# Decayed linear attention with gating, then a top-two mixture-of-experts feed-forward layer

A Trainium2 kernel in raw Bass, and a series of changes to it. Each change is traced through the code, then its result is given.

The kernel handles 4096 tokens as 32 tiles of 128 rows: each tile is loaded into the four-slot `x_ring`, normalised into `xn`, projected, attended with a decayed running state, gated, written to `out`, and routed to two of eight experts through a slot table in DRAM. A second loop then visits the experts, gathers their rows, applies two weight matrices and adds the scaled results back into `out`. Most matrix products split each operand into a high and a low part and accumulate three passes in PSUM. SP issues plain loads and stores, gpsimd issues the indirect transfers and some arithmetic, and the scalar, vector and tensor engines do the rest, each in its own instruction stream. Only counting semaphores order these streams: DMAs add 16 and compute instructions add 1, and the helpers `wait` and `Steps` place many of the waits, beside direct `wait_ge` calls.

## The inputs

The reference program's inputs, by name, type and shape:

~~~text
L0_attn_x: float32 [4, 1024, 512]
L0_attn_log_decay: float32 [16]
L0_attn_Wq: float32 [512, 512]
L0_attn_Wk: float32 [512, 512]
L0_attn_Wv: float32 [512, 512]
L0_attn_Wo: float32 [512, 512]
L0_attn_Wg1: float32 [512, 32]
L0_attn_Wg2: float32 [32, 512]
L0_attn_norm_w: float32 [512]
L0_ffn_Wg: float32 [512, 8]
L0_ffn_w1: float32 [8, 512, 2048]
L0_ffn_w2: float32 [8, 2048, 512]
~~~

## The kernel

This version passes the check below. Parts that the changes do not touch are left out, as marked.

~~~python
from contextlib import ExitStack
import concourse.bass as bass
import numpy as np
from concourse import mybir
F32 = mybir.dt.float32
F32R = mybir.dt.float32r
I32 = mybir.dt.int32
U32 = mybir.dt.uint32
ALU = mybir.AluOpType
ACT = mybir.ActivationFunctionType
AX = mybir.AxisListType
P = 128
BATCH, SEQ, D = 4, 1024, 512
TOKENS = BATCH * SEQ
TILES = TOKENS // P
CHUNKS = SEQ // P
DT = D // P
HEADS, HD = 16, 32
HPG = P // HD
GROUPS = HEADS // HPG
EPS = 1e-5
EXPERTS, TOP, FF = 8, 2, 2048
CAP = -(-5 * TOKENS * TOP // (4 * EXPERTS))
SLOT_TILES = CAP // P
FT = FF // P
FPC = 4
FCHUNKS = FT // FPC
BLOCKS = [4, 3, 3]
STARTS = [0, 4, 7]
REC = 2 + EXPERTS
PAD_ROWS = max(BLOCKS) * P
DROPPED = 2 * EXPERTS * CAP
UNITS = 8
UNITS_PER_EXPERT = 2 * FT
WEIGHT_UNITS = 4 * DT
def build(nc, x, log_decay, wq, wk, wv, wo, wg1, wg2, norm_w, w_route, w1, w2, out):
    assert sum(BLOCKS) * P == CAP and CAP % P == 0
    xn_dram = nc.dram_tensor("xn_rows", (TOKENS, D), F32, kind="Internal").ap()
    table = nc.dram_tensor("slot_table", (EXPERTS * CAP, REC), F32, kind="Internal").ap()
    x_rows = x.rearrange("b n d -> (b n) d")
    slots_of = table.rearrange("(e p j) r -> e p j r", e=EXPERTS, j=SLOT_TILES)
    with ExitStack() as ctx:
        attention_only, experts_only = ExitStack(), ExitStack()
        def sb(name, shape, dt=F32, where=ctx):
            return where.enter_context(nc.sbuf_tensor(name, shape, dt))
        def sem(name):
            return ctx.enter_context(nc.semaphore(name))
# ... lines 48 to 50 left out
        def ffn_chunk(c, where):
            for name, parts in (("w1_hi", w1_hi), ("w1_lo", w1_lo), ("w2_hi", w2_hi), ("w2_lo", w2_lo)):
                parts[c] = sb(f"{name}{c}", [P, FPC, D], F32R, where)
# ... lines 54 to 62 left out
        def asb(name, shape, dt=F32):
            return sb(name, shape, dt, attention_only)
        WSET = ("q", "k", "v", "o")
# ... lines 66 to 89 left out
        minus_half = asb("minus_half", [P, HEADS])
        x_ring = asb("x_ring", [P, 4, D])
        stats = asb("stats", [P, 6])
        moments = asb("moments", [P, 2])
# ... lines 94 to 121 left out
        ranked = asb("ranked", [P, 8])
        rank_no = asb("rank_no", [P, 8], U32)
        chosen_no = asb("chosen_no", [P, TOP])
        chosen = asb("chosen", [P, TOP, EXPERTS])
        takes = asb("takes", [P, EXPERTS])
        taken = asb("taken", [P, EXPERTS])
        place_of = asb("place_of", [P, EXPERTS])
        place_sel = asb("place_sel", [P, TOP, EXPERTS])
        place = asb("place", [P, TOP])
        over = asb("over", [P, TOP])
        slot_f = asb("slot_f", [P, TOP])
        slot_no = asb("slot_no", [P, TOP], I32)
        record = asb("record", [P, TOP, REC])
        attention_only.close()
        def esb(name, shape, dt=F32):
            return sb(name, shape, dt, experts_only)
        for c in range(1, FCHUNKS):
            ffn_chunk(c, experts_only)
        xT_hi = [esb(f"xT_hi{j}", [P, DT, n * P], F32R) for j, n in enumerate(BLOCKS)]
        xT_lo = [esb(f"xT_lo{j}", [P, DT, n * P], F32R) for j, n in enumerate(BLOCKS)]
        h_hi = [esb(f"h_hi{i}", [P, max(BLOCKS) * P], F32R) for i in range(2)]
        h_lo = [esb(f"h_lo{i}", [P, max(BLOCKS) * P], F32R) for i in range(2)]
        y = esb("y", [P, max(BLOCKS), D])
        experts_only.close()
        banks = [ctx.enter_context(nc.psum_tensor(f"bank{i}", [P, D], F32)) for i in range(8)]
        proj, tp, sc, o_bank, u_bank = banks[0:2], banks[2:4], banks[4:6], banks[6], banks[7]
        y_bank, xt_bank, h_bank = [banks[0], banks[1], banks[6], banks[7]], banks[2:4], banks[4:6]
        names = """waits_passed small_loaded consts_made tables_made tables_masked decay_made carry_zero
            x_loaded xn_ready xn_stored xnT_made xnT_hi_made xnT_lo_made var_ready rstd_ready
            q_projected k_projected v_projected g1_projected gate_projected
            q_ready k_ready v_ready g1_hi_made g1_lo_made tanh_ready
            q_turned k_turned qT_ready kT_ready scored masked
            kd_ready state_ready state_decayed inter_done updated attended
            gated_ready squared mean_sq_ready head_scale_ready normed_ready
            normed_turned oT_hi_made oT_lo_made out_projected y_ready out_stored
            logits_read takes_ready counted counts_read slots_ready routed
            attn_w_hi attn_w_lo small_hi small_lo
            table_init pads_init dve_step act_step
            rec_loaded gather_rows_ready add_rows_ready exp_ready
            x_turned xT_hi_made xT_lo_made h_done h_hi_ready h_lo_ready
            ffn_hi ffn_lo y_done y_by_act y_by_dve""".split()
        S = {n: sem(n) for n in names}
        x_early = [sem(f"x_loaded_early{i}") for i in range(2)]
        raw_loaded = [sem(f"raw_loaded{i}") for i in range(UNITS)]
        x_gathered = [sem(f"x_gathered{i}") for i in range(2)]
        y_added = [sem(f"y_added{i}") for i in range(max(BLOCKS))]
        block = ctx.enter_context(nc.Block())
        def snap(eng, v):
            return v if isinstance(v, int) else eng.snap(v)
        def wait(eng, *pairs, plain=False):
            for s, v in [(s, snap(eng, v)) for s, v in pairs]:
                eng.wait_ge(s if not isinstance(s, str) else S[s], v)
            if plain or eng in (nc.sync, nc.gpsimd):
                eng.sem_inc(S["waits_passed"], 1)
        class Steps:
            def __init__(self, eng, name):
                self.eng, self.sem, self.base, self.n = eng, S[name], 0, 0
            def begin(self, base):
                self.base, self.n = base, 0
            def __call__(self, instruction):
                instruction.then_inc(self.sem, 1)
                self.n += 1
                wait(self.eng, (self.sem, self.base + self.n), plain=True)
        STEPS_BEFORE, STEPS_TILE, STEPS_AHEAD, STEPS_NORM = 3, 0, 9, 1
        def tiles_loop(eng, body):
            with eng.Fori(0, BATCH - 1) as b:
                body.start_batch()
                with eng.Fori(0, CHUNKS) as c:
                    body(b * CHUNKS + c, b * (CHUNKS + 1) + c + 1, True, True)
            body.start_batch()
            first = (BATCH - 1) * CHUNKS
            with eng.Fori(0, CHUNKS - 2) as c:
                body(c + first, c + first + BATCH, True, True)
            for t in (TILES - 2, TILES - 1):
                body(t, t + BATCH, t < TILES - 1, False)
        def experts_loop(eng, body):
            with eng.Fori(0, EXPERTS - 1) as e:
                body(e, True)
            body(EXPERTS - 1, False)
        TURN_AT = {4: [6, 9, 12, FT - 1], 3: [8, 12, FT - 1]}
        def turns(j, follows):
            if j == len(BLOCKS) - 1 and not follows:
                return {}
            nj = (j + 1) % len(BLOCKS)
            return {f: (i, nj) for i, f in enumerate(TURN_AT[BLOCKS[nj]])}
        def split_units(j, f, follows):
            if j == 0 and f < 8:
                return [(0, 8 + 3 * f + i) for i in range(3)]
            if j == len(BLOCKS) - 1 and follows and 5 <= f < 13:
                return [(1, f - 5)]
            return []
        def unit_parts(u):
            c, i = u // 8, u % 8
            hi, lo = (w1_hi, w1_lo) if i < FPC else (w2_hi, w2_lo)
            return hi[c][:, i % FPC, :], lo[c][:, i % FPC, :]
        def unit_source(e, u):
            c, i = u // 8, u % 8
            if i < FPC:
                rows = w1.rearrange("e (t p) f -> (e t) p f", p=P)
                return rows[bass.ds(e * DT + i, 1), :, c * D:(c + 1) * D]
            rows = w2.rearrange("e (t p) d -> (e t) p d", p=P)
            return rows[bass.ds(e * FT + c * FPC + i % FPC, 1), :, :]
        @block.sync
        def _(sp):
            for t, arrived in enumerate((*x_early, S["x_loaded"])):
                sp.dma_start(x_ring[:, t, :], x_rows[t * P:(t + 1) * P, :]).then_inc(arrived, 16)
            sp.dma_start(small_raw[:, :, 0:HD], wg1.rearrange("(t p) n -> p t n", p=P)).then_inc(S["small_loaded"], 16)
            sp.dma_start(small_raw[:, :, HD:], w_route.rearrange("(t p) n -> p t n", p=P)).then_inc(S["small_loaded"], 16)
            sp.dma_start(g2_raw[:, :], wg2).then_inc(S["small_loaded"], 16)
            sp.dma_start(norm_col[:, :], norm_w.rearrange("(t p) -> p t", p=P),
                         allow_slow_non_contiguous=True).then_inc(S["small_loaded"], 16)
            sp.dma_start(ld_row[:, :], log_decay.partition_broadcast(P)).then_inc(S["small_loaded"], 16)
            ld_groups = log_decay.rearrange("(g h) -> h g", h=HPG)
            for h in range(HPG):
                sp.dma_start(ld_col[h * HD:(h + 1) * HD, :],
                             ld_groups[h, :].partition_broadcast(HD),
                             allow_slow_non_contiguous=True).then_inc(S["small_loaded"], 16)
            def store_xn(n):
                row = snap(sp, n * P)
                wait(sp, ("xn_ready", n + 1))
                sp.dma_start(xn_dram[bass.ds(row, P), :], xn[:, :]).then_inc(S["xn_stored"], 16)
            for u in range(WEIGHT_UNITS):
                if u == UNITS:
                    store_xn(0)
                w = (wq, wk, wv, wo)[u // DT]
                if u >= UNITS:
                    sp.wait_ge(S["attn_w_lo"], u - UNITS + 1)
                sp.dma_start(raw[:, u % UNITS, :], w[u % DT * P:(u % DT + 1) * P, :]).then_inc(raw_loaded[u % UNITS], 16)
            for u in range(UNITS):
                sp.wait_ge(S["attn_w_lo"], WEIGHT_UNITS - UNITS + u + 1)
                sp.dma_start(raw[:, u:u + 1, :], unit_source(0, u).rearrange("o p n -> p o n")).then_inc(raw_loaded[u], 16)
            store_xn(1)
            def tile(t):
                slot, x_row = snap(sp, (t + 3) & 3), snap(sp, (t + 3) * P)
                wait(sp, ("x_loaded", 16 * t + 16), ("y_ready", t))
                sp.dma_start(x_ring[:, bass.ds(slot, 1), :],
                             x_rows[bass.ds(x_row, P), :].unsqueeze(1)).then_inc(S["x_loaded"], 16)
                store_xn(t + 2)
                row = snap(sp, t * P)
                wait(sp, ("y_ready", t + 1))
                sp.dma_start(out[bass.ds(row, P), :], y_attn[:, :]).then_inc(S["out_stored"], 16)
            with sp.Fori(0, TILES - 3) as t:
                tile(t)
            store_xn(TILES - 1)
            for t in range(TILES - 3, TILES):
                sp.wait_ge(S["y_ready"], t + 1)
                sp.dma_start(out[t * P:(t + 1) * P, :], y_attn[:, :]).then_inc(S["out_stored"], 16)
            sp.wait_ge(S["routed"], 16 * TOP * TILES)
            sp.dma_start(slot_rec[:, :, :], slots_of[0]).then_inc(S["rec_loaded"], 16)
            def expert(e, follows):
                def load(de, u):
                    source = unit_source(snap(sp, e + de), u)
                    wait(sp, ("ffn_lo", UNITS_PER_EXPERT * e + UNITS_PER_EXPERT * de + u - UNITS + 1))
                    sp.wait_ge(S["attn_w_lo"], WEIGHT_UNITS)
                    sp.dma_start(raw[:, u % UNITS:u % UNITS + 1, :],
                                 source.rearrange("o p n -> p o n")).then_inc(raw_loaded[u % UNITS], 16)
                for u in range(UNITS, UNITS_PER_EXPERT):
                    load(0, u)
                if follows:
                    for u in range(UNITS):
                        load(1, u)
                    nxt = snap(sp, e + 1)
                    wait(sp, ("add_rows_ready", nxt))
                    sp.wait_ge(S["exp_ready"], 1)
                    sp.dma_start(slot_rec[:, :, :], slots_of[bass.ds(nxt, 1)].rearrange("o p j r -> (o p) j r")
                                 ).then_inc(S["rec_loaded"], 16)
            experts_loop(sp, expert)
            sp.wait_ge(S["out_stored"], 16 * TILES)
            for i, s in enumerate(y_added):
                sp.wait_ge(s, 16 * EXPERTS * sum(n > i for n in BLOCKS))
        @block.gpsimd
        def _(pool):
            g = nc.gpsimd
            made = [0]
            def const(instruction):
                made[0] += 1
                instruction.then_inc(S["consts_made"], 1)
                pool.wait_ge(S["consts_made"], made[0])
            const(g.memset(ident[:, :], 0.0))
            const(g.affine_select(out=ident[:, :], in_=ident[:, :], compare_op=ALU.not_equal, fill=1.0,
# ... lines 302 to 331 left out
            for i in range(PAD_ROWS // P):
                pool.dma_start(out[TOKENS + i * P:TOKENS + (i + 1) * P, :], y_attn[:, :]).then_inc(S["pads_init"], 16)
            pool.wait_ge(S["tables_made"], HEADS)
            g.affine_select(out=intra_decay[:, :, :, :].rearrange("p r g c -> p (r g) c"),
                            in_=intra_decay[:, :, :, :].rearrange("p r g c -> p (r g) c"),
                            compare_op=ALU.is_ge, fill=0.0, base=0, pattern=[[0, HEADS], [1, P]],
                            channel_multiplier=-1).then_inc(S["tables_masked"], 1)
            pool.wait_ge(S["table_init"], 16 * EXPERTS)
            def norm_scale(n):
                wait(pool, ("var_ready", n + 1))
                g.tensor_tensor(rstd[:, :], var_eps[:, :], minus_half[:, 0:1], ALU.pow).then_inc(S["rstd_ready"], 1)
            def route(n):
                for i in range(TOP):
                    wait(pool, ("slots_ready", n + 1))
                    pool.wait_ge(S["table_init"], 16 * EXPERTS)
                    pool.indirect_dma_start(table[:, :], bass.IndirectOffsetOnAxis(ap=slot_no[:, i:i + 1], axis=0),
                                            record[:, i, :], None, bounds_check=EXPERTS * CAP - 1,
                                            oob_is_err=False).then_inc(S["routed"], 16)
            norm_scale(0)
            norm_scale(1)
            route(0)
            def tile(t, n_state, ahead, norms):
                wait(pool, ("k_ready", t + 1))
                pool.wait_ge(S["decay_made"], 1)
                g.tensor_tensor(kd[:, :].rearrange("p (h d) -> p h d", d=HD),
                                k[:, :].rearrange("p (h d) -> p h d", d=HD),
                                k_decay[:, :].unsqueeze(2).to_broadcast([P, HEADS, HD]), ALU.mult).then_inc(S["kd_ready"], 1)
                wait(pool, ("state_ready", n_state))
                g.tensor_tensor(decayed[:, :, :], state[:, :, :],
                                chunk_decay[:, :].unsqueeze(2).to_broadcast([P, GROUPS, P]), ALU.mult).then_inc(S["state_decayed"], 1)
                wait(pool, ("mean_sq_ready", t + 1))
                g.tensor_tensor(head_scale[:, :], mean_sq[:, :], minus_half[:, :], ALU.pow).then_inc(S["head_scale_ready"], 1)
# ... lines 364 to 369 left out
            def gather(e, m0, j):
                for i in range(BLOCKS[j]):
                    jt = STARTS[j] + i
                    if not (isinstance(m0, int) and m0 + jt < 2):
                        wait(pool, ("x_turned", m0 + jt - 1))
                    pool.wait_ge(S["xn_stored"], 16 * TILES)
                    pool.indirect_dma_start(xg[:, jt % 2, :], None, xn_dram[:, :],
                                            bass.IndirectOffsetOnAxis(ap=gather_row[:, jt:jt + 1], axis=0),
                                            bounds_check=TOKENS - 1, oob_is_err=False).then_inc(x_gathered[jt % 2], 16)
            def scatter(e, j):
                uses = e * sum(n > 3 for n in BLOCKS) + (j > 0)
                wait(pool, *[(y_added[i], 16 * (len(BLOCKS) * e + j)) for i in range(3)], (y_added[3], 16 * uses))
                for i in range(BLOCKS[j]):
                    by_act = 6 * e + 2 * j + i // 2 + 1
                    by_dve = 4 * e + (0, 2, 3)[j] + i // 2 + 1
                    wait(pool, ("y_by_dve", by_dve) if i % 2 else ("y_by_act", by_act))
                    pool.wait_ge(S["pads_init"], 16 * (PAD_ROWS // P))
                    jt = STARTS[j] + i
                    pool.indirect_dma_start(out[:, :], bass.IndirectOffsetOnAxis(ap=add_row[:, jt:jt + 1], axis=0),
                                            y[:, i, :], None, compute_op=ALU.add).then_inc(y_added[i], 16)
            pool.wait_ge(S["gather_rows_ready"], 1)
            gather(0, 0, 0)
            pool.wait_ge(S["out_stored"], 16 * TILES)
            def expert(e, follows):
                m0 = SLOT_TILES * e
                gather(e, m0, 1)
                wait(pool, ("add_rows_ready", e + 1))
                scatter(e, 0)
                gather(e, m0, 2)
                scatter(e, 1)
                if follows:
                    wait(pool, ("gather_rows_ready", e + 2))
                    gather(e, m0 + SLOT_TILES, 0)
                scatter(e, 2)
            experts_loop(pool, expert)
        @block.scalar
        def _(act):
            a = nc.scalar
            act.wait_ge(S["small_loaded"], 16 * (5 + HPG))
            act.wait_ge(S["consts_made"], 8)
            act.wait_ge(S["decay_made"], 0) if False else None
            a.activation(k_decay[:, :], ld_row[:, :], ACT.Exp, scale=steps_left[:, 0:1])
            a.activation(chunk_decay[:, :], ld_col[:, :], ACT.Exp, scale=float(P))
            for i in range(GROUPS):
                last = a.activation(q_decay[:, i, :], col_plus1[:, :], ACT.Exp, scale=ld_col[:, i:i + 1])
            last.then_inc(S["decay_made"], 1)
            act.wait_ge(S["dve_step"], 1)
            for h in range(HEADS):
                a.activation(intra_decay[:, h % HPG, h // HPG, :], diff[:, :], ACT.Exp,
                             scale=ld_row[:, h:h + 1]).then_inc(S["tables_made"], 1)
            a.copy(g1_hi[:, :, :], small_raw[:, :, 0:HD]).then_inc(S["small_hi"], 1)
            a.copy(wr_hi[:, :, :], small_raw[:, :, HD:]).then_inc(S["small_hi"], 1)
            a.copy(g2_hi[:, :], g2_raw[:, :]).then_inc(S["small_hi"], 1)
            def xnT_high(n):
                wait(act, ("xnT_made", n + 1))
                a.copy(xnT_hi[:, :, :], tp[0][:, :].rearrange("p (t c) -> p t c", t=DT)).then_inc(S["xnT_hi_made"], 1)
            xnT_high(0)
            for u in range(WEIGHT_UNITS):
# ... lines 428 to 432 left out
                a.activation(w_hi[n][:, t, :], raw[:, u % UNITS, :], ACT.Copy, scale=scale).then_inc(S["attn_w_hi"], 1)
            def silu(n, dest, source, projected, ready):
                wait(act, (projected, n + 1))
                a.activation(dest[:, :], source[:, :], ACT.Silu).then_inc(S[ready], 1)
            def gate_high(n):
                wait(act, ("g1_projected", n + 1))
                a.copy(g1T_hi[:, :], proj[1][0:HD, 0:P]).then_inc(S["g1_hi_made"], 1)
            def gate_tanh(n):
                wait(act, ("gate_projected", n + 1), ("gated_ready", n))
                a.activation(tanh_g[:, :], proj[0][:, :], ACT.Tanh, scale=0.5).then_inc(S["tanh_ready"], 1)
# ... lines 443 to 465 left out
            def split_high(e, u):
                wait(act, (raw_loaded[u % UNITS], 16 * (WEIGHT_UNITS // UNITS + 1) + 16 * FPC * e + 16 * (u // UNITS)))
                a.copy(unit_parts(u)[0], raw[:, u % UNITS, :]).then_inc(S["ffn_hi"], 1)
            for u in range(UNITS):
                split_high(0, u)
            def turned_high(m, j, i):
                wait(act, ("x_turned", m + 1))
                a.copy(xT_hi[j][:, :, i * P:(i + 1) * P],
                       xt_bank[(STARTS[j] + i) % 2][:, :].rearrange("p (t c) -> p t c", t=DT)).then_inc(S["xT_hi_made"], 1)
            for i in range(BLOCKS[0]):
                turned_high(i, 0, i)
            def expert(e, follows):
                for j, n in enumerate(BLOCKS):
                    turn = turns(j, follows)
                    for f in range(FT):
# ... lines 481 to 483 left out
                            i, nj = turn[f]
                            turned_high(SLOT_TILES * e + SLOT_TILES * (nj == 0) + STARTS[nj] + i, nj, i)
                        for de, u in split_units(j, f, follows):
                            split_high(e + de, u)
                        if j == 0 and f == 9:
                            wait(act, ("rec_loaded", 16 * (e + 1)), ("add_rows_ready", e))
                            a.activation(slot_exp[:, :, :], slot_rec[:, :, 1:], ACT.Exp).then_inc(S["exp_ready"], 1)
                    for i in range(0, n, 2):
                        jt = STARTS[j] + i
                        wait(act, ("y_done", len(BLOCKS) * e + j + 1), ("add_rows_ready", e + 1),
                             (y_added[i], 16 * (len(BLOCKS) * e + j)))
                        a.activation(y[:, i, :], y_bank[i][:, :], ACT.Copy, scale=slot_gate[:, jt:jt + 1]).then_inc(S["y_by_act"], 1)
            experts_loop(act, expert)
        @block.vector
        def _(dve):
            v_ = nc.vector
            step = Steps(dve, "dve_step")
            dve.wait_ge(S["consts_made"], 8)
            step(v_.tensor_scalar(diff[:, :], diff[:, :], 0.0, None, ALU.max))
            dve.wait_ge(S["small_loaded"], 16 * (5 + HPG))
            step(v_.tensor_scalar(norm_col[:, :], norm_col[:, :], 0.5, None, ALU.mult))
            v_.memset(taken[:, :], 0.0).then_inc(S["carry_zero"], 1)
            def norm(n, after):
                if isinstance(n, int):
                    slot = n % 4
                else:
                    slot = snap(dve, n & 3)
                wait(dve, (x_early[n], 16) if isinstance(n, int) and n < 2 else ("x_loaded", 16 * (n - 1)))
                step(v_.bn_stats(stats[:, :], x_ring[:, bass.ds(slot, 1), :].rearrange("p o d -> p (o d)")))
                step(v_.bn_aggr(moments[:, :], stats[:, :]))
                v_.tensor_scalar(var_eps[:, :], moments[:, 1:2], EPS, None, ALU.add).then_inc(S["var_ready"], 1)
                after()
                if not (isinstance(n, int) and n == 0):
                    wait(dve, ("xnT_made", n), ("xn_stored", 16 * n))
                wait(dve, ("rstd_ready", n + 1))
                v_.tensor_scalar(xn[:, :], x_ring[:, bass.ds(slot, 1), :].rearrange("p o d -> p (o d)"),
                                 moments[:, 0:1], rstd[:, 0:1], ALU.subtract, ALU.mult).then_inc(S["xn_ready"], 1)
            def xnT_low(n):
                wait(dve, ("xnT_hi_made", n + 1))
                v_.tensor_tensor(xnT_lo[:, :, :], tp[0][:, :].rearrange("p (t c) -> p t c", t=DT),
                                 xnT_hi[:, :, :].bitcast(F32), ALU.subtract).then_inc(S["xnT_lo_made"], 1)
            def gate_low(n):
                wait(dve, ("g1_hi_made", n + 1))
                v_.tensor_tensor(g1T_lo[:, :], proj[1][0:HD, 0:P], g1T_hi[:, :].bitcast(F32),
                                 ALU.subtract).then_inc(S["g1_lo_made"], 1)
            def choose(n):
                wait(dve, ("g1_projected", n + 1))
                v_.tensor_copy(logits[:, :], proj[1][:, P:P + EXPERTS]).then_inc(S["logits_read"], 1)
                wait(dve, ("logits_read", n + 1), ("routed", 16 * TOP * n), plain=True)
                step(v_.max(ranked[:, :], logits[:, :]))
                v_.tensor_scalar(record[:, :, 2:], logits[:, :].unsqueeze(1).to_broadcast([P, TOP, EXPERTS]),
                                 ranked[:, 0:1], None, ALU.subtract)
                v_.tensor_scalar(record[:, :, 1], ranked[:, 0:TOP], ranked[:, 0:1], None, ALU.subtract)
                v_.tensor_scalar(record[:, :, 0], record[:, :, 0], float(P), None, ALU.add)
                step(v_.max_index(rank_no[:, :], ranked[:, :], logits[:, :]))
                step(v_.tensor_copy(chosen_no[:, :], rank_no[:, 0:TOP]))
                step(v_.tensor_tensor(chosen[:, :, :], expert_no[:, :].unsqueeze(1).to_broadcast([P, TOP, EXPERTS]),
                                      chosen_no[:, :].unsqueeze(2).to_broadcast([P, TOP, EXPERTS]), ALU.is_equal))
                v_.tensor_tensor(takes[:, :], chosen[:, 0, :], chosen[:, 1, :], ALU.add).then_inc(S["takes_ready"], 1)
            def give_slots(n):
                wait(dve, ("counted", n + 1))
                dve.wait_ge(S["carry_zero"], 1)
                step(v_.tensor_tensor(place_of[:, :], tp[1][:, 0:EXPERTS], taken[:, :], ALU.add))
                v_.tensor_tensor(taken[:, :], tp[1][:, EXPERTS:2 * EXPERTS], taken[:, :], ALU.add).then_inc(S["counts_read"], 1)
                step(v_.tensor_tensor(place_sel[:, :, :], chosen[:, :, :],
                                      place_of[:, :].unsqueeze(1).to_broadcast([P, TOP, EXPERTS]), ALU.mult))
                step(v_.tensor_reduce(place[:, :], place_sel[:, :, :], AX.X, ALU.add))
                v_.tensor_scalar(over[:, :], place[:, :], float(CAP), float(DROPPED), ALU.is_ge, ALU.mult)
                step(v_.scalar_tensor_tensor(slot_f[:, :], chosen_no[:, :], float(CAP), place[:, :], ALU.mult, ALU.add))
                v_.tensor_tensor(slot_no[:, :], slot_f[:, :], over[:, :], ALU.add).then_inc(S["slots_ready"], 1)
            nothing = lambda: None
            norm(0, nothing)
            dve.wait_ge(S["small_hi"], 3)
            v_.tensor_tensor(g1_lo[:, :, :], small_raw[:, :, 0:HD], g1_hi[:, :, :].bitcast(F32), ALU.subtract).then_inc(S["small_lo"], 1)
            v_.tensor_tensor(wr_lo[:, :, :], small_raw[:, :, HD:], wr_hi[:, :, :].bitcast(F32), ALU.subtract).then_inc(S["small_lo"], 1)
            v_.tensor_tensor(g2_lo[:, :], g2_raw[:, :], g2_hi[:, :].bitcast(F32), ALU.subtract).then_inc(S["small_lo"], 1)
            xnT_low(0)
            norm(1, nothing)
            for u in range(WEIGHT_UNITS):
# ... lines 563 to 565 left out
                if n == "o":
                    ins = v_.scalar_tensor_tensor(w_lo[n][:, t, :], raw[:, u % UNITS, :], norm_col[:, t:t + 1], hi,
                                                  ALU.mult, ALU.subtract)
                else:
                    ins = v_.tensor_tensor(w_lo[n][:, t, :], raw[:, u % UNITS, :], hi, ALU.subtract)
                ins.then_inc(S["attn_w_lo"], 1)
# ... lines 572 to 576 left out
            def tile(t, n_state, ahead, norms):
                step.begin(per_tile * t + prologue if norms else prologue + per_tile * (TILES - 2) + (t - TILES + 2) * (per_tile - 2))
                wait(dve, ("q_turned", t + 1))
                dve.wait_ge(S["decay_made"], 1)
                psum_q = tp[0][:, :].rearrange("p (g c) -> p g c", g=GROUPS)
                v_.tensor_copy(qT[:, :, :], psum_q)
# ... lines 583 to 585 left out
                for r in range(HPG):
                    wait(dve, ("scored", HPG * t + r + 1))
                    dve.wait_ge(S["tables_masked"], 1)
                    v_.tensor_tensor(scores[:, r, :, :], sc[r % 2][:, :].rearrange("p (g c) -> p g c", g=GROUPS),
                                     intra_decay[:, r, :, :], ALU.mult).then_inc(S["masked"], 1)
                wait(dve, ("updated", t + 1), ("state_decayed", t + 1))
                step(v_.tensor_tensor(update[:, :, :], u_bank[:, :].rearrange("p (g c) -> p g c", g=GROUPS),
                                      same_head[:, :].unsqueeze(1).to_broadcast([P, GROUPS, P]), ALU.mult))
                v_.tensor_tensor(state[:, :, :], update[:, :, :], decayed[:, :, :], ALU.add).then_inc(S["state_ready"], 1)
                wait(dve, ("attended", t + 1), ("tanh_ready", t + 1))
# ... lines 596 to 599 left out
                def rest():
                    if ahead:
                        gate_low(t + 1)
                        choose(t + 1)
                    wait(dve, ("head_scale_ready", t + 1))
                    v_.tensor_tensor(normed[:, :].rearrange("p (h d) -> p h d", d=HD),
                                     gated[:, :].rearrange("p (h d) -> p h d", d=HD),
                                     head_scale[:, :].unsqueeze(2).to_broadcast([P, HEADS, HD]), ALU.mult).then_inc(S["normed_ready"], 1)
                if norms:
                    norm(t + 2, rest)
# ... lines 610 to 616 left out
                slot = t % 4 if isinstance(t, int) else snap(dve, t & 3)
                wait(dve, ("out_projected", t + 1), ("out_stored", 16 * t))
                dve.wait_ge(S["pads_init"], 16 * (PAD_ROWS // P))
                v_.tensor_tensor(y_attn[:, :], proj[1][:, :], x_ring[:, bass.ds(slot, 1), :].rearrange("p o d -> p (o d)"),
                                 ALU.add).then_inc(S["y_ready"], 1)
                if ahead and norms:
                    assert step.n == per_tile, step.n
                elif ahead:
                    assert step.n == per_tile - 2, step.n
            def clear_state():
                v_.memset(state[:, :, :], 0.0).then_inc(S["state_ready"], 1)
# ... lines 628 to 630 left out
            def split_low(e, u):
                wait(dve, ("ffn_hi", UNITS_PER_EXPERT * e + u + 1))
                hi, lo = unit_parts(u)
                v_.tensor_tensor(lo, raw[:, u % UNITS, :], hi.bitcast(F32), ALU.subtract).then_inc(S["ffn_lo"], 1)
            def gather_rows(e):
                wait(dve, ("rec_loaded", 16 * (e + 1)))
                v_.tensor_scalar(gather_row[:, :], slot_rec[:, :, 0], float(TOKENS - 1), None, ALU.min).then_inc(S["gather_rows_ready"], 1)
# ... lines 638 to 640 left out
            def turned_low(m, j, i):
                wait(dve, ("xT_hi_made", m + 1))
                part = slice(i * P, (i + 1) * P)
                v_.tensor_tensor(xT_lo[j][:, :, part], xt_bank[(STARTS[j] + i) % 2][:, :].rearrange("p (t c) -> p t c", t=DT),
                                 xT_hi[j][:, :, part].bitcast(F32), ALU.subtract).then_inc(S["xT_lo_made"], 1)
# ... lines 646 to 649 left out
            def expert(e, follows):
                step.begin(per_expert * e + after_attention)
                for j, n in enumerate(BLOCKS):
                    turn = turns(j, follows)
                    for f in range(FT):
# ... lines 655 to 662 left out
                        if j == 0 and f == 10:
# ... lines 664 to 667 left out
                            step(v_.tensor_tensor(slot_gate[:, :], slot_sum[:, :], slot_exp[:, :, 0], ALU.mult))
                            v_.tensor_copy(add_row[:, :], slot_rec[:, :, 0]).then_inc(S["add_rows_ready"], 1)
                        if j == 2 and f == 2 and follows:
                            wait(dve, *[(s, 16 * (SLOT_TILES // 2) * e + 16 * (SLOT_TILES // 2)) for s in x_gathered])
                            gather_rows(e + 1)
                    for i in range(1, n, 2):
                        jt = STARTS[j] + i
                        wait(dve, ("y_done", len(BLOCKS) * e + j + 1),
                             (y_added[i], 16 * (e + (j > 0)) if i == 3 else 16 * (len(BLOCKS) * e + j)))
                        v_.tensor_scalar(y[:, i, :], y_bank[i][:, :], slot_gate[:, jt:jt + 1], None, ALU.mult).then_inc(S["y_by_dve"], 1)
                assert step.n == per_expert
            experts_loop(dve, expert)
        @block.tensor
        def _(pe):
            mm = nc.tensor.matmul
            def product(dest, left, right, k_tiles=1, at=lambda ap, t: ap, at_r=None):
                at_r = at_r or at
                passes = [(0, 0), (0, 1), (1, 0)]
                n = k_tiles * len(passes)
                i = 0
                for t in range(k_tiles):
                    for l, r in passes:
                        last = mm(dest, at(left[l], t), at_r(right[r], t), start=(i == 0), stop=(i == n - 1))
                        i += 1
                return last
            def turn(dest, source, tiles):
                for t in range(tiles):
                    last = nc.tensor.transpose(dest[:, t * P:(t + 1) * P], source[:, t * P:(t + 1) * P], ident[:, :])
                return last
            slab = lambda ap, t: ap[:, t, :]
            xnT = (xnT_hi, xnT_lo)
            def project(n, name, dest, done):
                product(dest[:, :], xnT, (w_hi[name], w_lo[name]), DT, slab).then_inc(S[done], 1)
            def turn_xn(n):
                wait(pe, ("xn_ready", n + 1))
                turn(tp[0], xn, DT).then_inc(S["xnT_made"], 1)
            def project_small(n):
                product(proj[1][0:HD, 0:P], (g1_hi, g1_lo), xnT, DT, slab)
                product(proj[1][:, P:P + EXPERTS], xnT, (wr_hi, wr_lo), DT, slab).then_inc(S["g1_projected"], 1)
            def project_gate(n):
                wait(pe, ("g1_lo_made", n + 1))
                product(proj[0][:, :], (g1T_hi, g1T_lo), (g2_hi, g2_lo), 1,
                        lambda ap, t: ap[:, :]).then_inc(S["gate_projected"], 1)
            def count(n):
                wait(pe, ("takes_ready", n + 1))
                mm(tp[1][:, 0:EXPERTS], before[:, :], takes[:, :], start=True, stop=True)
                mm(tp[1][:, EXPERTS:2 * EXPERTS], ones[:, :], takes[:, :], start=True, stop=True).then_inc(S["counted"], 1)
            pe.wait_ge(S["consts_made"], 11)
            turn_xn(0)
            pe.wait_ge(S["xnT_lo_made"], 1)
# ... lines 718 to 731 left out
            def tile(t, n_state, ahead, norms):
# ... lines 733 to 764 left out
                if ahead:
                    wait(pe, ("y_ready", t))
                    project(t + 1, "k", proj[1], "k_projected")
                    wait(pe, ("q_ready", t + 2))
# ... lines 769 to 773 left out
                if ahead:
                    wait(pe, ("v_ready", t + 2))
                    project_gate(t + 1)
                    wait(pe, ("logits_read", t + 2))
                wait(pe, ("oT_lo_made", t + 1))
                if ahead:
# ... lines 780 to 783 left out
            def turn_gathered(m, uses, j, i):
                slot = (STARTS[j] + i) % 2
                wait(pe, (x_gathered[slot], 16 * uses))
                if not (isinstance(m, int) and m < 2):
                    wait(pe, ("xT_lo_made", m - 1))
                turn(xt_bank[slot], xg[:, slot, :], DT).then_inc(S["x_turned"], 1)
            for i in range(BLOCKS[0]):
                turn_gathered(i, i // 2 + 1, 0, i)
            def expert(e, follows):
                for j, n in enumerate(BLOCKS):
                    xT = (xT_hi[j], xT_lo[j])
                    turn_here = turns(j, follows)
                    def up(f):
                        if j == 0 and f % FPC == 0:
                            wait(pe, ("ffn_lo", UNITS_PER_EXPERT * e + 8 * (f // FPC + 1)))
                        c = f // FPC
                        cols = slice(f % FPC * P, (f % FPC + 1) * P)
                        product(h_bank[f % 2][:, 0:n * P], (w1_hi[c], w1_lo[c]), xT, DT,
                                lambda ap, t: ap[:, t, cols], lambda ap, t: ap[:, t, :]).then_inc(S["h_done"], 1)
                    def down(f):
                        wait(pe, ("h_lo_ready", FT * (len(BLOCKS) * e + j) + f + 1))
                        if f == 0:
                            wait(pe, ("y_by_act", 6 * e + 2 * j), ("y_by_dve", 4 * e + (0, 2, 3)[j]))
                        c = f // FPC
                        for i in range(n):
                            part = slice(i * P, (i + 1) * P)
                            for l, (hx, wx) in enumerate(((h_hi, w2_hi), (h_hi, w2_lo), (h_lo, w2_hi))):
                                last = mm(y_bank[i][:, :], hx[f % 2][:, part], wx[c][:, f % FPC, :],
                                          start=(f == 0 and l == 0), stop=(f == FT - 1 and l == 2))
                        return last
# ... lines 814 to 825 left out
_INS = ["L0_attn_x", "L0_attn_log_decay", "L0_attn_Wq", "L0_attn_Wk", "L0_attn_Wv", "L0_attn_Wo", "L0_attn_Wg1",
        "L0_attn_Wg2", "L0_attn_norm_w", "L0_ffn_Wg", "L0_ffn_w1", "L0_ffn_w2"]
def kernel(**inputs):
# ... lines 829 to 833 left out
    for name in _INS:
        a = np.ascontiguousarray(inputs[name])
        arrays[f"in_{name}"] = a
        args.append(nc.dram_tensor(f"in_{name}", a.shape, _mybir.dt.from_np(a.dtype), kind="ExternalInput").ap())
    args.append(nc.dram_tensor("out_rows", (TOKENS + PAD_ROWS, D), F32, kind="ExternalOutput").ap())
# ... lines 839 to 842 left out
~~~

## The check

Each version is built for the chip and then run in the instruction-level simulator with its race detector on. The run must end, and the outputs must be finite and agree with the reference within bounds. A version can fail by a data race (a PSUM bank conflict among them), a semaphore race, a deadlock, NaN or inf, wrong values, a read of memory that it has not written, or a refusal by the build. The simulator fills memory that was never written with NaN and refuses most reads of bytes that still belong to an earlier tile.

## Change 1, to the kernel above

This one passes the check and is taken as given; a later change starts from it.

~~~diff
--- before.py
+++ after.py
@@ -237,8 +237,8 @@
                              ld_groups[h, :].partition_broadcast(HD),
                              allow_slow_non_contiguous=True).then_inc(S["small_loaded"], 16)
             def store_xn(n):
-                row = snap(sp, n * P)
-                wait(sp, ("xn_ready", n + 1))
+                row, ready = snap(sp, n * P), snap(sp, n + 1)
+                sp.wait_ge(S["xn_ready"], ready)
                 sp.dma_start(xn_dram[bass.ds(row, P), :], xn[:, :]).then_inc(S["xn_stored"], 16)
             for u in range(WEIGHT_UNITS):
                 if u == UNITS:
~~~

## Change 2, to the kernel above

~~~diff
--- before.py
+++ after.py
@@ -165,12 +165,15 @@
         raw_loaded = [sem(f"raw_loaded{i}") for i in range(UNITS)]
         x_gathered = [sem(f"x_gathered{i}") for i in range(2)]
         y_added = [sem(f"y_added{i}") for i in range(max(BLOCKS))]
+        STARTS_AT_ONE = ("y_ready", "out_stored", "add_rows_ready", "y_by_act", "y_by_dve",
+                         "adds_over")
         block = ctx.enter_context(nc.Block())
         def snap(eng, v):
             return v if isinstance(v, int) else eng.snap(v)
         def wait(eng, *pairs, plain=False):
-            for s, v in [(s, snap(eng, v)) for s, v in pairs]:
-                eng.wait_ge(s if not isinstance(s, str) else S[s], v)
+            values = [snap(eng, v + (s in STARTS_AT_ONE)) for s, v in pairs]
+            for (s, _), v in zip(pairs, values):
+                eng.wait_ge(S[s] if isinstance(s, str) else s, v)
             if plain or eng in (nc.sync, nc.gpsimd):
                 eng.sem_inc(S["waits_passed"], 1)
         class Steps:
~~~

The change makes `wait` add one to the awaited value of every semaphore named in `STARTS_AT_ONE` and leaves direct `wait_ge` calls as they were. Two things are to be checked: whether each listed semaphore receives a matching extra increment before its first wait, and whether the tensor engine's wait on `("y_ready", t)` can be met before that tile's `out_projected` is signalled.

`y_ready` is raised by the vector engine's add into `y_attn`, once per tile. It counts from zero: SP's unshifted `sp.wait_ge(S["y_ready"], t + 1)` is followed by the store of tile t. `out_stored` gets 16 per stored tile, and the final direct wait for `16 * TILES` is exactly 32 stores. The diff adds the tuple, edits `wait` and adds no increment, so for tile 0 the shifted waits on `("y_ready", t)` and `("out_stored", 16 * t)` ask for 1 where they asked for 0.

In the tensor engine's `tile(0)`, `wait(pe, ("y_ready", t))` now needs count 1. That count is tile 0's own add, which stands behind `("out_projected", t + 1)`, so the wait cannot be met before that signal.

The same add also stands behind `("out_stored", 16 * t)`, now 1. The first `out_stored` increments come from SP's store in `tile(0)`, and SP is held at the head of `tile(0)` by `("y_ready", t)`, now 1. So `y_ready` needs `out_stored`, `out_stored` needs SP, and SP needs `y_ready`. SP and the tensor engine stay parked on `y_ready` at 0.

Verdict: it deadlocks.

Result: the version deadlocked.

~~~text
DeadlockException: Deadlock detected!
simulate(): machine quiescent with 46 timeline(s) still parked — deadlock:
  core 0 I-123: parked on SemWait { wait: SyncWait { sync_type: semaphore, id: 147, ant_name: Some("y_ready"), wait_mode: sem_ge_reg, wait_value: None, wait_reg: Some("SP_tmp_120") }, receive_overhead_ns: 0 }
  core 0 I-1324: parked on SemWait { wait: SyncWait { sync_type: semaphore, id: 116, ant_name: Some("k_projected"), wait_mode: sem_ge_reg, wait_value: None, wait_reg: Some("Activation_tmp_1315") }, receive_overhead_ns: 8 }
  core 0 I-1326: parked on DeviceAcquire { device: Engine { engine: Activation, component: WAIT_STAGE }, role: OTHER, parts: DeviceParts { mask: 65535, mode: 0 } }
[cut]
~~~

## Change 3, on top of change 1

~~~diff
--- before.py
+++ after.py
@@ -146,7 +146,7 @@
         banks = [ctx.enter_context(nc.psum_tensor(f"bank{i}", [P, D], F32)) for i in range(8)]
         proj, tp, sc, o_bank, u_bank = banks[0:2], banks[2:4], banks[4:6], banks[6], banks[7]
         y_bank, xt_bank, h_bank = [banks[0], banks[1], banks[6], banks[7]], banks[2:4], banks[4:6]
-        names = """waits_passed small_loaded consts_made tables_made tables_masked decay_made carry_zero
+        names = """small_loaded consts_made tables_made tables_masked decay_made carry_zero
             x_loaded xn_ready xn_stored xnT_made xnT_hi_made xnT_lo_made var_ready rstd_ready
             q_projected k_projected v_projected g1_projected gate_projected
             q_ready k_ready v_ready g1_hi_made g1_lo_made tanh_ready
@@ -172,7 +172,7 @@
             for s, v in [(s, snap(eng, v)) for s, v in pairs]:
                 eng.wait_ge(s if not isinstance(s, str) else S[s], v)
             if plain or eng in (nc.sync, nc.gpsimd):
-                eng.sem_inc(S["waits_passed"], 1)
+                eng.wait_ge(S["consts_made"], 1)
         class Steps:
             def __init__(self, eng, name):
                 self.eng, self.sem, self.base, self.n = eng, S[name], 0, 0
~~~

The change removes the semaphore `waits_passed` and ends each plain, sync or gpsimd `wait` with a wait for `consts_made` to reach 1. Two things are to be checked: whether each instruction after `wait`, including those after a `Steps` call, is still held until every listed pair is met, and whether the `consts_made` wait can always be met without a deadlock or semaphore race.

The loop in `wait` issues one `eng.wait_ge` per pair, in the same order as in the version it starts from. The new `eng.wait_ge(S["consts_made"], 1)` follows in the same stream, so it adds a condition and takes none away. In `Steps.__call__` the instruction still gets `then_inc(self.sem, 1)`, `self.n` still grows by one, and `(self.sem, self.base + self.n)` is still awaited before anything later on that engine. `wait` never touches `self.n`, so the asserted step totals stay. `store_xn` already waits with a direct `sp.wait_ge` and does not pass through the edited line.

`consts_made` is raised by `const`, whose first use, `const(g.memset(ident[:, :], 0.0))`, is the first instruction of the gpsimd block. `const` waits through `pool.wait_ge(S["consts_made"], made[0])`, not through `wait`, so the first count needs no other engine. The tensor engine's own wait for 11 shows the count climbing past 1, and a rising count satisfies `wait_ge` 1 on every later trip. The added line reads the semaphore without writing it, so it gives the count no second writer.

Verdict: it passes the check.

Result: the version passed the check.

## Change 4, to the kernel above

~~~diff
--- before.py
+++ after.py
@@ -146,7 +146,7 @@
         banks = [ctx.enter_context(nc.psum_tensor(f"bank{i}", [P, D], F32)) for i in range(8)]
         proj, tp, sc, o_bank, u_bank = banks[0:2], banks[2:4], banks[4:6], banks[6], banks[7]
         y_bank, xt_bank, h_bank = [banks[0], banks[1], banks[6], banks[7]], banks[2:4], banks[4:6]
-        names = """waits_passed small_loaded consts_made tables_made tables_masked decay_made carry_zero
+        names = """small_loaded consts_made tables_made tables_masked decay_made carry_zero
             x_loaded xn_ready xn_stored xnT_made xnT_hi_made xnT_lo_made var_ready rstd_ready
             q_projected k_projected v_projected g1_projected gate_projected
             q_ready k_ready v_ready g1_hi_made g1_lo_made tanh_ready
@@ -172,7 +172,7 @@
             for s, v in [(s, snap(eng, v)) for s, v in pairs]:
                 eng.wait_ge(s if not isinstance(s, str) else S[s], v)
             if plain or eng in (nc.sync, nc.gpsimd):
-                eng.sem_inc(S["waits_passed"], 1)
+                eng.wait_ge(S["consts_made"], 1)
         class Steps:
             def __init__(self, eng, name):
                 self.eng, self.sem, self.base, self.n = eng, S[name], 0, 0
~~~

The change deletes `waits_passed` and replaces its increment in `wait` with a wait on `consts_made` at 1. Two things are to be checked: whether the DMAs in `store_xn`, `load`, `gather` and `scatter` still start only after all their waits when a second wait follows in place of an increment, and whether `consts_made` reaches 1 without depending on any engine that waits for it.

`wait` snaps all its values, issues an `eng.wait_ge` for each pair, and only then reaches the edited line. In `store_xn` SP awaits `("xn_ready", n + 1)`, then `consts_made`, then issues the copy. In `load` it awaits the `ffn_lo` count that frees slot `u % UNITS`, then `consts_made`, then `attn_w_lo` at `WEIGHT_UNITS` = 16. `gather` keeps `("x_turned", m0 + jt - 1)`, which says that the tile two earlier has left the same half of `xg`, and then `xn_stored`. `scatter` keeps its four `y_added` counts and, per row tile, `y_by_act` or `y_by_dve`. Each DMA behind a `wait` keeps its old waits and is held by `consts_made` as well; the increment that stood there only raised a number.

`consts_made` gets its first increment from `const(g.memset(ident[:, :], 0.0))`, with which the gpsimd block opens. `const` uses `pool.wait_ge` directly and awaits only its own running total, so no SP, scalar, vector or tensor work precedes it. gpsimd reaches its first printed call of `wait`, in `norm_scale(0)`, after that increment. SP's first call, in `store_xn(0)`, therefore awaits a count that arrives unaided.

Verdict: it passes the check.

Result: the version passed the check.

## Change 5, on top of change 4

~~~diff
--- before.py
+++ after.py
@@ -508,7 +508,7 @@
                     slot = n % 4
                 else:
                     slot = snap(dve, n & 3)
-                wait(dve, (x_early[n], 16) if isinstance(n, int) and n < 2 else ("x_loaded", 16 * (n - 1)))
+                wait(dve, ("x_loaded", 16 * n + 16))
                 step(v_.bn_stats(stats[:, :], x_ring[:, bass.ds(slot, 1), :].rearrange("p o d -> p (o d)")))
                 step(v_.bn_aggr(moments[:, :], stats[:, :]))
                 v_.tensor_scalar(var_eps[:, :], moments[:, 1:2], EPS, None, ALU.add).then_inc(S["var_ready"], 1)
@@ -529,7 +529,7 @@
             def choose(n):
                 wait(dve, ("g1_projected", n + 1))
                 v_.tensor_copy(logits[:, :], proj[1][:, P:P + EXPERTS]).then_inc(S["logits_read"], 1)
-                wait(dve, ("logits_read", n + 1), ("routed", 16 * TOP * n), plain=True)
+                wait(dve, ("logits_read", n + 1), ("routed", 16 * TOP * n))
                 step(v_.max(ranked[:, :], logits[:, :]))
                 v_.tensor_scalar(record[:, :, 2:], logits[:, :].unsqueeze(1).to_broadcast([P, TOP, EXPERTS]),
                                  ranked[:, 0:1], None, ALU.subtract)
~~~

The change makes `norm` wait for `x_loaded` at `16 * n + 16` for every tile and drops `plain=True` from the wait in `choose`. Two things are to be checked: whether `x_loaded` reaches that count exactly when tile `n` is in `x_ring`, given which semaphore each load increments, and whether `v_.max` in `choose` still follows the completed copy into `logits`.

SP's first loop gives tiles 0 and 1 their 16 on `x_early[0]` and `x_early[1]`; only tile 2 adds to `x_loaded`. From tile 2 on, tile n therefore brings `x_loaded` to 16(n - 1), while the new wait asks for 16n + 16, the count of tile n + 2. `norm(0)` asks for 16, which tile 2's load supplies. A wait that can be met lets the engine run on.

`norm(1)` asks for 32. The next 16 come from the load in SP's `tile(0)`, which SP issues after its weight loop. In that loop, at u = 8, SP waits for `attn_w_lo` to reach 1. The vector engine raises `attn_w_lo` in `for u in range(WEIGHT_UNITS)`, which stands after `norm(1, nothing)`. So `norm(1)` needs `x_loaded` at 32, SP needs `attn_w_lo` at 1 before it can add to 16, and `attn_w_lo` stays 0 until `norm(1)` ends.

In `choose`, `wait` still issues `wait_ge` on `logits_read` at n + 1, raised by the completed copy, so `v_.max` stays ordered. The circle closes before any `choose` inside `tile` is reached.

Verdict: it deadlocks.

Result: the version deadlocked.

~~~text
DeadlockException: Deadlock detected!
simulate(): machine quiescent with 45 timeline(s) still parked — deadlock:
  core 0 I-1268: parked on SemWait { wait: SyncWait { sync_type: semaphore, id: 179, ant_name: Some("raw_loaded0"), wait_mode: sem_ge_imm, wait_value: Some(32), wait_reg: None }, receive_overhead_ns: 8 }
  core 0 I-1270: parked on DeviceAcquire { device: Engine { engine: Activation, component: WAIT_STAGE }, role: OTHER, parts: DeviceParts { mask: 65535, mode: 0 } }
  core 0 I-1272: parked on DeviceAcquire { device: Engine { engine: Activation, component: WAIT_STAGE }, role: OTHER, parts: DeviceParts { mask: 65535, mode: 0 } }
  core 0 I-1274: parked on DeviceAcquire { device: Engine { engine: Activation, component: WAIT_STAGE }, role: OTHER, parts: DeviceParts { mask: 65535, mode: 0 } }
[cut]
~~~
